# A change to a kernel

A Trainium2 kernel in raw Bass. Each change is traced through the code before it is run; then its result is given, and at the end why.

## The inputs

From the reference program:

~~~python
kernel_name = 'mk_conv_seq_d2_conv_nchw512_610ad9'
~~~

The reference program's inputs, by name, type and shape:

~~~text
x: float32 [8, 512, 32, 32]
L0_conv_norm_w: float32 [512]
L0_conv_norm_b: float32 [512]
L0_conv_qkv_w: float32 [1536, 512]
L0_conv_proj_w: float32 [512, 512]
L0_conv_proj_b: float32 [512]
L1_conv_Wq: float32 [64, 512]
L1_conv_bq: float32 [64]
L1_conv_Wv: float32 [512, 512]
L1_conv_bv: float32 [512]
L1_conv_gamma: float32 [1]
~~~

## The kernel

This version passes the check below. Parts that the changes do not touch are left out, as marked.

~~~python
from contextlib import ExitStack
import numpy as np
import concourse.bass as bass
from concourse import mybir
B, C, N = 8, 512, 1024
P = 128
KT = C // P
ST = N // P
QT = ST // 2
HEADS = 8
D = C // HEADS
HALF = 512
NH = N // HALF
# ... lines 14 to 16 left out
F32 = mybir.dt.float32
# ... lines 18 to 24 left out
TILES = HEADS * ST + NH * ST
MAX_AHEAD = 11
PROLOGUE = (
    ("v", 0), ("v", 1), ("qk", 0, 0), ("qk", 0, 1), ("v", 2), ("max", 0, 0), ("qk", 1, 0), ("max", 0, 1),
# ... lines 29 to 35 stand in the diff
    ("max", HEADS, 3), ("v1a", 4), ("max", HEADS, 4), ("v1b", 4), ("max", HEADS, 5), ("max", HEADS, 6), ("v1a", 5),
    ("max", HEADS, 7), ("v1b", 5), ("v1a", 6), ("v1b", 6), ("v1a", 7), ("s1",), ("v1b", 7),
)
STATS_AT = {0: (0, 1, 2), 1: (3, 4, 5), 2: (6, 7)}
# ... lines 40 to 48 left out
PIECES = tuple(slice(i * P, (i + 1) * P) for i in range(FIRST_PIECES)) + (slice(HALF, 3 * N // 4), slice(3 * N // 4, N))
# ... lines 50 to 59 left out
def units(h, j):
    first = second = None
    if h + 2 < HEADS:
        first = {0: ("qk", h + 2, 0, 3), 4: ("qk", h + 2, 1, 3)}.get(j)
        second = {1: ("qk", h + 2, 1, 0), 2: ("qk", h + 2, 1, 1), 3: ("qk", h + 2, 1, 2)}.get(j)
# ... lines 65 to 67 left out
        what = PROJECT_AT[h, j]
# ... lines 69 to 82 left out
def place(what):
# ... lines 84 to 92 left out
    return {"pv": "acc", "proj": "m0", "den": "s1"}.get(kind) or OUT_PAIRS[what[1]]
def psum_uses():
# ... lines 95 to 101 left out
    for what in PROLOGUE:
        if what[0] not in ("vb", "row"):
# ... lines 104 to 119 left out
    for what in LAYER1:
        if what[0] not in ("v1b", "s1"):
            add(("v1", what[1]) if what[0] == "v1a" else what)
    for n in range(NH):
        add(("den", n))
        for pair in ("acc", *MISC):
            uses[pair].append(("o", n))
# ... lines 127 to 132 stand in the diff
def filling(im, what, pair=None):
    pair = pair or pair_of(what)
    signalled = [w for w in USES[pair] if w[0] != "pv" and (w[0], pair) != ("o", "acc")]
    return im * len(signalled) + signalled.index(what) + 1
def use(im, what, pair=None, done=0):
    pair = pair or pair_of(what)
    return 1 + im * len(USES[pair]) + USES[pair].index(what) + done
def slot_of(h):
# ... lines 141 to 147 stand in the diff
        def sem(name):
            return ctx.enter_context(nc.semaphore(name))
        qk_hl = nc.dram_tensor("qk_hl", [HEADS + 1, P, 2, KT * P], F32, kind="Internal").ap()
        v_hl = nc.dram_tensor("v_hl", [P, 2, KT * C], F32, kind="Internal").ap()
        v1_hl = nc.dram_tensor("v1_hl", [P, 2, KT * C], F32, kind="Internal").ap()
        p_hl = nc.dram_tensor("p_hl", [KT, P, 2, C], F32, kind="Internal").ap()
        rden_row = nc.dram_tensor("rden_row", [2, N], F32, kind="Internal").ap()
        v_size = ST * (HEADS // 2) * 3 * D
        v_shape = [P, v_size + D]
        with ExitStack() as shared:
            hh_f, hl_f = (shared.enter_context(nc.sbuf_tensor(n, [P, N], F32)) for n in ("hh_f", "hl_f"))
            wv_f = shared.enter_context(nc.sbuf_tensor("wv_f", [P, 2, KT, C], F32))
            vl_f = shared.enter_context(nc.sbuf_tensor("vl_f", v_shape, F32))
            x_in = shared.enter_context(nc.sbuf_tensor("x_in", [P, KT, N], F32))
        hh_0 = sb("hh", [P, N], F32R)
        hl_0 = sb("hl", [P, N], F32R)
        w_v = sb("w_v", [P, 2, KT, C], F32R)
        vl = sb("vl", v_shape, F32R)
        x_r = sb("x_r", [P, KT, N], F32R)
        vh = sb("vh", v_shape, F32R)
        x_mid = sb("x_mid", [P, KT, N])
        xh = sb("xh", [P, KT, N], F32R)
        xl = sb("xl", [P, KT, N], F32R)
        w_p_0 = sb("w_p", [P, 2, C], F32R)
        w_p_2 = sb("w_p2", [P, 2, C], F32R)
        w_qk = [sb(f"w_qk{i}", [P, 2, KT, P], F32R) for i in range(2)]
        k_hl = [sb(f"k_hl{i}", [P, N], F32R)[:] for i in range(2)]
        q_hh = [sb(f"q_hh{i}", [P, N], F32R)[:] for i in range(2)]
        q_lm = [sb(f"q_lm{i}", [P, N], F32R)[:] for i in range(2)]
        k_h1 = [sb(f"k_h1{i}", [P, N], F32R) for i in range(2)]
        eh = [sb(f"eh{i}", [P, N], F32R) for i in range(2)]
# ... lines 179 to 185 stand in the diff
        mx = [sb(f"mx{i}", [P, ST], F32R) for i in range(2)]
        cols = sb("cols", [P, 5, KT])
        pb_c, nw_c, nb_c, bv_c, gb_c = (cols[:, i, :] for i in range(5))
        scal = sb("scal", [P, 2])
        bq_c, gamma_c = scal[:, 0:1], scal[:, 1:2]
        stats = sb("stats", [P, KT, NH, 6])
        mv = sb("mv", [P, KT, 2])
        gm = sb("gm", [P, 6, KT])
        mean_c, dev_c, var_c, rstd_c, fac_c, minus_half = (gm[:, i, :] for i in range(6))
# ... lines 195 to 203 stand in the diff
        norm_hi, norm_lo = sem("norm_hi"), sem("norm_lo")
        g_hi, max_ready, row_back = sem("g_hi"), sem("max_ready"), sem("row_back")
        tail_scaled, tail_hi, tail_lo, tail_end_lo = (
            sem(n) for n in ("tail_scaled", "tail_hi", "tail_lo", "tail_end_lo")
        )
        v_hi, mid_hi, mid_lo = sem("v_hi"), sem("mid_hi"), sem("mid_lo")
        wqk_loaded = [sem(f"wqk_loaded{i}") for i in range(2)]
        wv_loaded, wp_loaded, wp_kept, wp1_read = sem("wv_loaded"), sem("wp_loaded"), sem("wp_kept"), sem("wp1_read")
        k_hi, q_hi, q_dup = sem("k_hi"), sem("q_hi"), sem("q_dup")
        qk_twin = [sem(f"qk_twin{i}") for i in range(2)]
        e_hi, e_full, hi_done, pv_done = sem("e_hi"), sem("e_full"), sem("hi_done"), sem("pv_done")
        h_hi, h_lo, h_scaled = sem("h_hi"), sem("h_lo"), sem("h_scaled")
        den_spread, rden_ready, rden_out, rden_back = (
            sem(n) for n in ("den_spread", "rden_ready", "rden_out", "rden_back")
        )
        t1_filled, t1_drained = sem("t1_filled"), sem("t1_drained")
        residual, o_scaled = sem("residual"), sem("o_scaled")
        out_ready, out_done, dve_step = sem("out_ready"), sem("out_done"), sem("dve_step")
        def half(n):
            return slice(n * HALF, (n + 1) * HALF)
        def rows_of(h):
            return slice(D * (h % 2), D * (h % 2) + D)
# ... lines 226 to 244 left out
        def chunk(i):
            return w_v[:, i // 2, 2 * (i % 2) : 2 * (i % 2) + 2, :].rearrange("p k n -> p (k n)")
        for tiles, i in ((k_hl, 0), (q_hh, 1), (q_lm, 2)):
            tiles.append(chunk(i))
        hh = [hh_0[:], x_r[:, 0, :], x_r[:, 2, :], k_hl[0]]
        hl = [hl_0[:], x_r[:, 1, :], x_r[:, 3, :], q_hh[0]]
# ... lines 251 to 305 stand in the diff
                    wqk_loaded[i], 16
                )
            def load_wp(p):
                sp.dma_start(w_p[p].bitcast(F32), p_hl[p]).then_inc(wp_loaded, 16)
            def load_wv(src):
                for part in range(2):
                    sp.dma_start(
                        w_v[:, part].rearrange("p k n -> p (k n)").bitcast(F32), src[:, part]
                    ).then_inc(wv_loaded, 16)
            def load_wv1(part):
                high, low = v1_hl[:, 0], v1_hl[:, 1].rearrange("p (k n) -> p k n", k=KT)
                if part == 0:
                    sp.dma_start(w_v[:, 0].rearrange("p k n -> p (k n)").bitcast(F32), high).then_inc(wv_loaded, 16)
                k = slice(part * KT // 2, (part + 1) * KT // 2)
                sp.dma_start(w_v[:, 1, k, :].bitcast(F32), low[:, k, :]).then_inc(wv_loaded, 16)
# ... lines 321 to 346 left out
            def spread_denominators(b, h):
                sp.wait_ge(drained["acc"], use(b, ("pv", h), done=1))
                r = rows_of(h + 1).start
                sp.dma_start(den_c[:], hf[r : r + 1, :]).then_inc(den_spread, 16)
            def return_inverses(b, h):
# ... lines 352 to 354 left out
                sp.dma_start(
                    hl[set_of(h // 2)][rows_of(h), :].bitcast(F32), rden_row[h % 2 : h % 2 + 1, :].to_broadcast([D, N])
                ).then_inc(rden_back, 16)
            def image(b, image_x, image_out, next_x):
                for h in range(HEADS):
# ... lines 360 to 368 left out
                    if h == 5 and next_x is not None:
# ... lines 370 to 373 left out
                    if h == 1:
                        sp.wait_ge(out_done, 16 + b * NH * 16)
                        sp.dma_start(x_mid[:], image_x).then_inc(mid_loaded, 16)
# ... lines 377 to 386 left out
                if next_x is not None:
                    wait_filled(b, ("out", KT - 1, 1))
                    sp.dma_start(x_in[:], next_x).then_inc(x_loaded, 16)
# ... lines 390 to 393 left out
                if next_x is not None:
                    wait_filled(b, ("v1", ST - 1))
                    load_wv(v_hl)
                for n in range(NH):
                    sp.wait_ge(out_ready, b * NH + n + 1)
# ... lines 399 to 405 stand in the diff
            for b in range(B):
                image(b, x[b], out[b], x[b + 1] if b + 1 < B else None)
                if b + 1 < B:
# ... lines 409 to 411 left out
        def _(pool):
            pool.sem_inc(h_lo, 1)
            nc.gpsimd.memset(minus_half, -0.5)
            nc.gpsimd.memset(ones[:].bitcast(F32), 1.0)
            nc.gpsimd.memset(k_h1[0][:].bitcast(F32), -1.0)
            nc.gpsimd.memset(k_h1[1][:].bitcast(F32), -1.0).then_inc(ones_set, 1)
            pool.wait_ge(ones_set, 1)
# ... lines 419 to 434 stand in the diff
                    high, low = hh[set_of(h // 2)][r, :], hl[set_of(h // 2)][r, :]
                    pool.wait_ge(rden_back, 16 * (b * LAST + h + 1))
                    nc.gpsimd.tensor_tensor(hf[r, :], hf[r, :], low.bitcast(F32), ALU.mult).then_inc(h_scaled, 1)
                    pool.wait_ge(h_scaled, b * LAST + h + 1)
                    pool.wait_ge(h_hi, b * LAST + h + 1)
                    nc.gpsimd.tensor_tensor(low, hf[r, :], high.bitcast(F32), ALU.subtract).then_inc(h_lo, 1)
                    pool.wait_ge(h_lo, 1 + b * LAST + h + 1)
                r = rows_of(LAST)
                for i, c in enumerate(PIECES[:-1]):
                    pool.wait_ge(tail_hi, b * len(PIECES) + i + 1)
                    nc.gpsimd.tensor_tensor(hl[3][r, c], hf[r, c], hh[3][r, c].bitcast(F32), ALU.subtract).then_inc(tail_lo, 1)
                if not last:
                    invert_deviation(b + 1)
                pool.wait_ge(residual, (b + 1) * KT)
                for n in range(NH):
                    for i, m in enumerate(OUT_ORDER):
# ... lines 451 to 455 left out
                        x_part = x_mid[:, m, half(n)]
                        added = nc.gpsimd.tensor_tensor(x_part, outs[m], x_part, ALU.add)
                    added.then_inc(out_ready, 1)
            for b in range(B):
                image(b, b == B - 1)
# ... lines 461 to 471 stand in the diff
            def wait_filled(im, what, pair=None):
                act.wait_ge(filled[pair or pair_of(what)], filling(im, what, pair))
            def split_v(im, j, layer):
                wait_filled(im, (("v", "v1")[layer], j))
                ps = bank[S[j % 2]][:, 0:C]
                if layer:
                    dst, ps = all_v1(vh, j), ps.rearrange("p (m n) -> p m n", m=KT)
                else:
                    dst, ps = heads_v(vh, j), ps.rearrange("p (a c d) -> p a c d", c=2, d=D)
                nc.scalar.activation(dst, ps, ACT.Copy).then_inc(v_hi, 1)
            def split_qk(im, h, n):
                wait_filled(im, ("qk", h, n))
                s, c, ps = slot_of(h), half(n), misc(pair_of(("qk", h, n)))
                nc.scalar.activation(k_hl[s][0:D, c], ps[D:P, :], ACT.Copy).then_inc(k_hi, 1)
                nc.scalar.activation(q_hh[s][0:D, c], ps[0:D, :], ACT.Copy).then_inc(q_hi, 1)
            def twin_q(im, h, n):
                s, c = slot_of(h), half(n)
                act.wait_ge(q_hi, im * HEADS * NH + h * NH + n + 1)
                nc.scalar.activation(q_hh[s][D:P, c], q_hh[s][0:D, c].bitcast(F32), ACT.Copy).then_inc(q_dup, 1)
            def exp_high(b, i, src, width, scale):
                act.wait_ge(hi_done, 1 + b * TILES + max(i - 1, 0))
                nc.scalar.activation(eh[i % 2][:, 0:width], src, ACT.Exp, scale=scale).then_inc(e_hi, 1)
            def exp_full(src, scale):
                nc.scalar.activation(src, src, ACT.Exp, scale=scale).then_inc(e_full, 1)
            def head_exp_high(im, i):
                wait_filled(im, ("s", *divmod(i, ST)))
# ... lines 498 to 523 stand in the diff
                    act.wait_ge(pv_done, 1 + b * TILES + (h + 1) * ST)
                    act.wait_ge(h_lo, 1 + b * LAST + h)
                    nc.scalar.activation(hf[:], bank["acc"][:], ACT.Copy).then_inc(drained["acc"], 1)
                def head_hi(h):
                    act.wait_ge(h_scaled, b * LAST + h + 1)
                    r = rows_of(h)
                    nc.scalar.activation(hh[set_of(h // 2)][r, :], hf[r, :], ACT.Copy).then_inc(h_hi, 1)
                def tail_hi_piece(i):
# ... lines 532 to 536 left out
                    nc.scalar.activation(hh[3][r, c], hf[r, c], ACT.Copy).then_inc(tail_hi, 1)
                for h in range(HEADS):
                    for j in range(ST):
                        i = h * ST + j
                        split = {0: (h + 2, 0), 4: (h + 2, 1)}.get(j) if h + 2 < HEADS else None
# ... lines 542 to 545 left out
                        if split:
                            split_qk(b, *split)
                        if i + 1 < HEADS * ST:
                            head_exp_full(i + 1)
                        if split:
                            twin_q(b, *split)
# ... lines 552 to 555 left out
                def mid_hi_part(m, n):
                    what = ("out", m, n)
                    act.wait_ge(drained[pair_of(what)], use(b, what, done=1))
                    nc.scalar.activation(xh[:, m, half(n)], x_mid[:, m, half(n)], ACT.Copy).then_inc(mid_hi, 1)
# ... lines 560 to 568 left out
                def split_g(n):
                    wait_filled(b, ("g", n))
                    for dst, r in ((q_hh[0], slice(0, P)), (k_h1[0], slice(0, D)), (k_hl[0], slice(0, D))):
                        last_part = nc.scalar.activation(
                            dst[r, half(n)], misc(MISC[n])[r, :], ACT.Identity, bias=bq_c[r, :]
# ... lines 574 to 585 left out
                def copy_outputs():
                    act.wait_ge(pv_done, 1 + b * TILES + (HEADS + 1) * ST)
                    nc.scalar.activation(hh_f[:], bank["acc"][:], ACT.Copy).then_inc(drained["acc"], 1)
                    wait_filled(b, ("den", 0))
                    nc.scalar.activation(hf[:, half(0)], bank["s1"][:, half(0)], ACT.Copy).then_inc(drained["s1"], 1)
                for i in range(NH * ST):
# ... lines 592 to 594 left out
                    for k in RESIDUAL_AT.get(i, ()):
                        act.wait_ge(mid_lo, (b + 1) * NH * KT)
                        nc.scalar.activation(
                            x_mid[:, k, :], x_mid[:, k, :], ACT.Identity, bias=gb_c[:, k : k + 1]
# ... lines 599 to 601 left out
                    if not last:
                        for k in NORM_HI.get(i, ()):
                            norm_hi_part(b + 1, k)
                wait_filled(b, ("den", 1))
                nc.scalar.activation(hf[:, half(0)], bank["s1"][:, half(0)], ACT.Copy).then_inc(drained["s1"], 1)
            for b in range(B):
                image(b, b == B - 1)
                if b + 1 < B:
                    prologue(b + 1, PROLOGUE)
        @block.vector
# ... lines 612 to 630 stand in the diff
            def channel_moments(link, last_stats):
                link(last_stats)
                nc.vector.memset(dev_c, 0.0)
                for k in range(KT):
                    last = nc.vector.bn_aggr(mv[:, k, :], stats[:, k, :, :])
                last.then_inc(stat_ready, 1)
            def group_mean(im, link):
# ... lines 638 to 641 left out
                link(nc.vector.tensor_tensor(dev_c, mv[:, :, 0], mean_c, ALU.subtract))
                link(nc.vector.tensor_tensor(dev_c, dev_c, dev_c, ALU.mult))
                nc.vector.tensor_tensor(dev_c, dev_c, mv[:, :, 1], ALU.add).then_inc(stat_ready, 1)
            def group_variance(im, link):
# ... lines 646 to 648 left out
                link(nc.vector.tensor_tensor(fac_c, rstd_c, nw_c, ALU.mult))
            def norm_y(k):
                c = slice(k, k + 1)
                nc.vector.tensor_scalar(
                    x_in[:, k, :], x_in[:, k, :], mean_c[:, c], fac_c[:, c], ALU.subtract, ALU.mult
                ).then_inc(y_ready, 1)
            def norm_lo_part(im, k):
                dve.wait_ge(norm_hi, im * KT + k + 1)
                nc.vector.scalar_tensor_tensor(
                    out=xl[:, k, :], in0=x_in[:, k, :], scalar=nb_c[:, k : k + 1],
                    in1=xh[:, k, :].bitcast(F32), op0=ALU.add, op1=ALU.subtract,
                ).then_inc(norm_lo, 1)
# ... lines 661 to 664 left out
            def split_v_lo(im, j, layer):
                dve.wait_ge(v_hi, im * 2 * ST + layer * ST + j + 1)
                ps = bank[S[j % 2]][:, 0:C]
                if layer:
                    low, high, ps = all_v1(vl, j), all_v1(vh, j), ps.rearrange("p (m n) -> p m n", m=KT)
                else:
                    low, high = heads_v(vl, j), heads_v(vh, j)
                    ps = ps.rearrange("p (a c d) -> p a c d", c=2, d=D)
                drain(nc.vector.tensor_tensor(low, ps, high.bitcast(F32), ALU.subtract), (("v", "v1")[layer], j))
            def lo_k(im, h, n):
                s, c, ps = slot_of(h), half(n), misc(pair_of(("qk", h, n)))
                dve.wait_ge(k_hi, im * HEADS * NH + h * NH + n + 1)
                nc.vector.tensor_tensor(k_hl[s][D:P, c], ps[D:P, :], k_hl[s][0:D, c].bitcast(F32), ALU.subtract)
            def lo_q(im, h, n):
                s, c, ps = slot_of(h), half(n), misc(pair_of(("qk", h, n)))
                dve.wait_ge(q_hi, im * HEADS * NH + h * NH + n + 1)
                drain(
                    nc.vector.tensor_tensor(q_lm[s][0:D, c], ps[0:D, :], q_hh[s][0:D, c].bitcast(F32), ALU.subtract),
                    ("qk", h, n),
                )
            def row_max(im, h, t, only=None):
                for n, (pair, what) in enumerate(max_uses(h, t)):
# ... lines 687 to 694 left out
            def full_max(im, h, n):
# ... lines 696 to 698 left out
                tiles = slice(n * QT, (n + 1) * QT)
                nc.vector.reduce_max(mx[h % 2][:, tiles], mx_half[h % 2][:, tiles, :], AX_X).then_inc(max_ready, 1)
            def prologue(im, steps):
# ... lines 702 to 707 stand in the diff
                    if what[0] == "max":
# ... lines 709 to 726 stand in the diff
                steps = [0]
                def link(ins):
                    ins.then_inc(dve_step, 1)
                    steps[0] += 1
                    dve.wait_ge(dve_step, b * DVE_LINKS + START_LINKS + steps[0])
                def exp_lo(i, emptied, src, width):
                    dve.wait_ge(e_full, b * TILES + i + 1)
                    dve.wait_ge(pv_done, 1 + b * TILES + max(i - 1, 0))
                    nc.vector.tensor_tensor(
                        el[i % 2][:, 0:width], src, eh[i % 2][:, 0:width].bitcast(F32), ALU.subtract
                    ).then_inc(emptied, 1)
                def head_exp_lo(h, j):
                    exp_lo(h * ST + j, drained[S[j % 2]], bank[S[j % 2]][:], N)
                def add_proj(m, n):
# ... lines 741 to 744 left out
                    x_part = x_mid[:, m, half(n)]
                    drain(
                        nc.vector.scalar_tensor_tensor(
                            out=x_part, in0=misc("m0"), scalar=pb_c[:, m : m + 1], in1=x_part, op0=ALU.add, op1=ALU.add
# ... lines 749 to 754 left out
                def normalise_piece(i):
                    r, den_rows, c = rows_of(LAST), rows_of(LAST + 1), PIECES[i]
                    link(nc.vector.reciprocal(hf[r, c], bank["acc"][den_rows, c]))
                    nc.vector.tensor_tensor(hf[r, c], bank["acc"][r, c], hf[r, c], ALU.mult).then_inc(
                        drained["acc"] if i == len(PIECES) - 1 else tail_scaled, 1
                    )
                for h in range(HEADS):
                    for j in range(ST):
# ... lines 763 to 770 left out
                        if j == 1 and h + 2 < HEADS:
                            lo_q(b, h + 2, 0)
# ... lines 773 to 778 left out
                        if h + 2 < HEADS and j in (0, 4):
                            lo_k(b, h + 2, j // 4)
                        if h + 2 < HEADS and j == 4:
                            lo_q(b, h + 2, 1)
# ... lines 783 to 786 left out
                def add_out(m, n):
                    what = ("out", m, n)
                    wait_filled(b, what)
                    x_part = x_mid[:, m, half(n)]
                    if (m, n) in WHOLE:
                        added = nc.vector.scalar_tensor_tensor(
                            out=x_part, in0=out_bank(m, n), scalar=pb_c[:, m : m + 1], in1=x_part, op0=ALU.add, op1=ALU.add
                        )
                    else:
                        added = nc.vector.tensor_tensor(x_part, out_bank(m, n), x_part, ALU.add)
                    drain(added, what)
                def mid_lo_part(m, n):
                    dve.wait_ge(mid_hi, b * NH * KT + n * KT + m + 1)
                    nc.vector.tensor_tensor(
                        xl[:, m, half(n)], x_mid[:, m, half(n)], xh[:, m, half(n)].bitcast(F32), ALU.subtract
# ... lines 802 to 809 left out
                nc.vector.tensor_tensor(hl[3][r, c], hf[r, c], hh[3][r, c].bitcast(F32), ALU.subtract).then_inc(tail_end_lo, 1)
# ... lines 811 to 815 left out
                def lo_g(n):
                    dve.wait_ge(g_hi, b * NH + n + 1)
                    for dst, r in ((q_lm[0], slice(0, D)), (k_hl[0], slice(D, P))):
                        low = nc.vector.scalar_tensor_tensor(
                            out=dst[r, half(n)], in0=misc(MISC[n])[r, :], scalar=bq_c[r, :],
                            in1=q_hh[0][r, half(n)].bitcast(F32), op0=ALU.add, op1=ALU.subtract,
# ... lines 822 to 834 left out
                def scale_output(n, m):
                    src = out_of(m) if n else outs[m]
                    return nc.vector.scalar_tensor_tensor(
                        out=outs[m], in0=src, scalar=gamma_c, in1=hf[:, half(1)], op0=ALU.mult, op1=ALU.mult
                    )
                for i in range(NH * ST):
                    exp_lo(HEADS * ST + i, t1_drained, bank["s0"][:, half(i % 2)], HALF)
                    if i == ST:
                        for pair in MISC:
                            wait_filled(b, ("o", 0), pair)
                            drain(nc.vector.tensor_copy(hl_f[:, half(MISC.index(pair))], misc(pair)), ("o", 0), pair)
                    if i == INVERT1_AT:
                        dve.wait_ge(drained["s1"], use(b, ("den", 0), done=1))
                        link(nc.vector.reciprocal(hf[:, half(1)], hf[:, half(0)]))
# ... lines 849 to 853 left out
                    if not last:
                        if i == min(STATS_AT):
                            dve.wait_ge(x_loaded, (b + 2) * 16)
                        for k in STATS_AT.get(i, ()):
                            last_stats = statistics(k)
                        if i == max(STATS_AT):
                            channel_moments(link, last_stats)
# ... lines 861 to 864 left out
                        for k in NORM_Y.get(i, ()):
                            norm_y(k)
                        for k in NORM_LO.get(i, ()):
                            norm_lo_part(b + 1, k)
                dve.wait_ge(drained["s1"], use(b, ("den", 1), done=1))
                link(nc.vector.reciprocal(hf[:, half(1)], hf[:, half(0)]))
# ... lines 871 to 880 left out
                assert steps[0] == DVE_LINKS - (4 if last else 0), steps
            for b in range(B):
                image(b, b == B - 1)
                if b + 1 < B:
                    prologue(b + 1, PROLOGUE)
        @block.tensor
# ... lines 887 to 893 stand in the diff
                nc.tensor.matmul(bank["s1"][:, HALF : HALF + KT], grp[:], values, start=True, stop=True).then_inc(
                    grp_filled, 1
                )
# ... lines 897 to 907 left out
            def project_v(im, j, layer, ks=range(KT)):
                what = (("v", "v1")[layer], j)
                if j == 0:
                    pe.wait_ge(wv_loaded, 16 * (5 * im + 3 * layer + 2))
                if 0 in ks:
                    wait_free(im, what)
                t = slice(j * P, (j + 1) * P)
                for k in ks:
                    last = product(
                        bank[S[j % 2]][:, 0:C], (xh[:, k, t], xl[:, k, t]), (w_v[:, 0, k, :], w_v[:, 1, k, :]),
                        k == 0, k == KT - 1,
                    )
                if KT - 1 in ks:
                    fill(last, what)
            def qk_part(im, h, n, k):
                what = ("qk", h, n)
                w = w_qk[h % 2]
                if k == 0:
                    wait_free(im, what)
                    if n == 0:
                        pe.wait_ge(wqk_loaded[h % 2], 16 * (im * (HEADS // 2 + (h + 1) % 2) + h // 2 + 2))
                last = product(
                    misc(place(what)), (w[:, 0, k, :], w[:, 1, k, :]), (xh[:, k, half(n)], xl[:, k, half(n)]),
                    k == 0, k == KT - 1,
                )
                if k == KT - 1:
                    fill(last, what)
            def max_part(im, h, t, only=None):
                s = slot_of(h)
                uses = max_uses(h, t)
                for n in range(NH):
# ... lines 939 to 945 left out
                    elif t == 0:
# ... lines 947 to 951 left out
                    queries = slice(t // QT * HALF + t % QT, (t // QT + 1) * HALF, QT)
# ... lines 953 to 966 left out
            def head_scores(im, h, j):
# ... lines 968 to 970 left out
                    pe.wait_ge(row_back, 16 * NH * (im * (HEADS + 1) + h + 1))
                    pe.wait_ge(qk_twin[h % 2], 16 * (im * (HEADS // 2) + h // 2 + 1))
                for a, (key, n) in enumerate(key_tiles(h, j)):
# ... lines 974 to 984 stand in the diff
                    if what[0] == "vb":
                        project_v(im, what[1], 0, range(KT // 2, KT))
                    if what[0] == "qk":
                        for k in range(KT):
                            qk_part(im, *what[1:], k)
# ... lines 990 to 992 left out
                for k in range(KT - 1):
                    qk_part(im, 2, 0, k)
            def image(b, last_image):
                def head_pv_hi(h, j, a):
# ... lines 997 to 1002 left out
                    moving = eh[i % 2][:, half(a)]
                    nc.tensor.matmul(bank["acc"][:, half(n)], head_v(vh, h, key), moving, start=key == 0, stop=False)
                    last = nc.tensor.matmul(
                        bank["acc"][:, half(n)], head_v(vl, h, key), moving, start=False, stop=False
# ... lines 1007 to 1009 left out
                def head_pv_lo(h, j):
                    i = h * ST + j
                    wait_drained(b, ("s", h, j))
                    for a, (key, n) in enumerate(key_tiles(h, j)):
                        last = nc.tensor.matmul(
                            bank["acc"][:, half(n)], head_v(vh, h, key), el[i % 2][:, half(a)],
# ... lines 1016 to 1018 left out
                def project_pair(ps, p, m, n, start, stop):
                    w, i, c = slice(m * P, (m + 1) * P), set_of(p), half(n)
# ... lines 1021 to 1053 left out
                def unit(work):
                    if work and work[0] == "qk":
                        qk_part(b, *work[1:])
# ... lines 1057 to 1087 left out
                def project_g(n):
                    what = ("g", n)
                    if n == 0:
                        pe.wait_ge(wqk_loaded[0], 16 * (b * (HEADS // 2 + 1) + HEADS // 2 + 2))
# ... lines 1092 to 1100 left out
                def scores1(i):
# ... lines 1102 to 1106 left out
                    scores(HEADS, bank["s0"][:, half(i % 2)], slice(j * P, (j + 1) * P), n).then_inc(t1_filled, 1)
                for what in LAYER1:
                    if what[0] == "g":
                        project_g(what[1])
                    if what[0] == "v1":
                        project_v(b, what[1], 1)
                    if what[0] == "v1a":
                        project_v(b, what[1], 1, range(KT // 2))
                    if what[0] == "v1b":
                        project_v(b, what[1], 1, range(KT // 2, KT))
# ... lines 1117 to 1125 left out
                def pv_hi1(n, j):
                    i = HEADS * ST + n * ST + j
                    pe.wait_ge(e_hi, b * TILES + i + 1)
                    moving = eh[i % 2][:, 0:HALF]
                    for m in OUT_ORDER:
                        if j == 0 and m != 1:
                            wait_free(b, ("o", n), out_pair(m))
                        nc.tensor.matmul(out_of(m), v1_part(vh, j, m), moving, start=j == 0, stop=False)
                        nc.tensor.matmul(out_of(m), v1_part(vl, j, m), moving, start=False, stop=False)
# ... lines 1135 to 1137 left out
                def pv_lo1(n, j):
# ... lines 1139 to 1141 left out
                    moving = el[i % 2][:, 0:HALF]
                    for m in OUT_ORDER:
# ... lines 1144 to 1147 left out
                        last = nc.tensor.matmul(out_of(m), v1_part(vh, j, m), moving, start=False, stop=end)
# ... lines 1149 to 1166 left out
            prologue(0, FIRST_PROLOGUE)
            pe.wait_ge(ones_set, 2)
            for b in range(B):
                image(b, b == B - 1)
                if b + 1 < B:
                    prologue(b + 1, PROLOGUE)
def kernel(x, L0_conv_norm_w, L0_conv_norm_b, L0_conv_qkv_w, L0_conv_proj_w, L0_conv_proj_b, L1_conv_Wq, L1_conv_bq, L1_conv_Wv, L1_conv_bv, L1_conv_gamma):
    import concourse.bacc as bacc
    from concourse.bass_utils import run_bass_kernel_spmd
    def array(a):
        return np.ascontiguousarray(np.asarray(a))
# ... lines 1178 to 1182 left out
    arrays = {
        "x": array(x).reshape(B, C, N),
        "wqk": qkv[:, 0 : 2 * D].reshape(HEADS, 2 * D, KT, P).transpose(3, 0, 2, 1).reshape(P, -1),
        "wv": stationary(qkv[:, 2 * D :].reshape(C, C)).reshape(P, -1),
        "wv1": stationary(L1_conv_Wv).reshape(P, -1),
        "wp": stationary(L0_conv_proj_w).reshape(P, -1),
        "wq1": stationary(np.concatenate([array(L1_conv_Wq)] * 2)).reshape(P, -1),
        "pb": by_channel(L0_conv_proj_b),
        "norm_w": by_channel(L0_conv_norm_w),
        "norm_b": by_channel(L0_conv_norm_b),
        "bv1": by_channel(L1_conv_bv),
# ... lines 1194 to 1200 stand in the diff
    aps = [nc.dram_tensor(n, a.shape, F32, kind="ExternalInput").ap() for n, a in arrays.items()]
    out = nc.dram_tensor("out", (B, C, N), F32, kind="ExternalOutput").ap()
    aps[0], out = (a.rearrange("b (k p) n -> b p k n", p=P) for a in (aps[0], out))
    attention_kernel(nc, *aps, out)
    result = run_bass_kernel_spmd(nc, [arrays], core_ids=[0])
    return result.results[0]["out"].reshape(np.shape(x))
~~~

## The check

Each version is built for the chip and then run in the instruction-level simulator with its race detector on. The run must end, and the outputs must be finite and agree with the reference within bounds. A version can fail by a data race, a semaphore race, a deadlock, NaN or inf, wrong values, a read of memory that it has not written, or a refusal by the build. The simulator fills memory that was never written with NaN and refuses most reads of bytes that still belong to an earlier tile.

## Change 1, to the kernel above

~~~diff
--- before.py
+++ after.py
@@ -29,7 +29,8 @@
     ("v", 3), ("max", 0, 2), ("qk", 1, 1), ("max", 0, 3), ("v", 4), ("max", 0, 4), ("max", 0, 5), ("v", 5),
     ("max", 0, 6), ("max", 0, 7), ("v", 6), ("max", 1, 0), ("va", 7), ("max", 1, 1), ("vb", 7), ("max", 1, 2),
 )
-FIRST_PROLOGUE = PROLOGUE[2:4] + PROLOGUE[0:2] + PROLOGUE[4:]
+FIRST_PROLOGUE = (("qk0",),) + PROLOGUE[0:2] + PROLOGUE[4:]
+SPLIT_AT = {0: (3,), 1: (4,), 2: (5,), 3: (6,), 4: (7,)}
 LAYER1 = (
     ("g", 0), ("v1", 0), ("g", 1), ("v1", 1),
     ("v1a", 2), ("max", HEADS, 0), ("v1b", 2), ("max", HEADS, 1), ("v1a", 3), ("max", HEADS, 2), ("v1b", 3),
@@ -127,6 +128,7 @@
     return uses
 USES = psum_uses()
 START_LINKS = 5
+W2_PIECES = 8
 DVE_LINKS = 12
 def pair_of(what):
     return next(pair for pair in USES if what in USES[pair])
@@ -141,7 +143,7 @@
     return 0 if h == HEADS else h % 3
 def set_of(p):
     return p
-def attention_kernel(nc, x, wqk, wv, wv1, wp, wq1, pb, norm_w, norm_b, bv1, bq1, gamma, group, ident, out):
+def attention_kernel(nc, x, wqk, wv, wv1, wp, wq1, pb, norm_w, norm_b, bv1, bq1, gamma, group, out):
     with ExitStack() as ctx:
         def sb(name, shape, dt=F32):
             return ctx.enter_context(nc.sbuf_tensor(name, shape, dt))
@@ -179,7 +181,6 @@
         el = [sb(f"el{i}", [P, N], F32R) for i in range(2)]
         hf = sb("hf", [P, N])
         den_c, rden_c = sb("den_c", [P, N // P]), sb("rden_c", [P, N // P])
-        eye = sb("eye", [P, P])
         grp = sb("grp", [P, P])
         ones = sb("ones", [P, P], F32R)
         mx_half = [sb(f"mx_half{i}", [P, ST, NH]) for i in range(2)]
@@ -195,9 +196,11 @@
         bank = {n: ctx.enter_context(nc.psum_tensor(f"ps_{n}", [P, N], F32)) for n in ("s0", "s1", "acc", "misc")}
         filled = {n: sem(f"{n}_filled") for n in USES}
         drained = {n: sem(f"{n}_drained") for n in USES}
-        wqk_in, wv_in, w2_in = sem("wqk_in"), sem("wv_in"), sem("w2_in")
+        wqk_in, wv_in, w2_in = sem("wqk_in"), sem("wv_in"), [sem(f"w2_in{i}") for i in range(W2_PIECES)]
+        w2_out = [sem(f"w2_out{i}") for i in range(W2_PIECES)]
+        x_part = [sem(f"x_part{k}") for k in range(KT)]
         w_hi, w_split, w2_hi, w2_split = sem("w_hi"), sem("w_split"), sem("w2_hi"), sem("w2_split")
-        wqk_out, wv_out, w2_out = sem("wqk_out"), sem("wv_out"), sem("w2_out")
+        wqk_out, wv_out = sem("wqk_out"), sem("wv_out")
         consts_in, ones_set, x_loaded, mid_loaded = sem("consts_in"), sem("ones_set"), sem("x_loaded"), sem("mid_loaded")
         stat_ready, grp_filled, mean_taken = sem("stat_ready"), sem("grp_filled"), sem("mean_taken")
         var_ready, rstd_ready, y_ready = sem("var_ready"), sem("rstd_ready"), sem("y_ready")
@@ -251,55 +254,60 @@
         w_p = [w_p_0[:], chunk(3), w_p_2[:], q_lm[0]]
         w_p = [t if len(t.shape) == 3 else t.rearrange("p (a n) -> p a n", a=2) for t in w_p]
         outs = [t[:, half(i)] for t in (hh_f, hl_f) for i in range(NH)]
-        wqk_high, wqk_low, wqk_raw = (t[:, 0 : HEADS * KT * P] for t in (vh, vl, vl_f))
-        wqk_parts = [wqk_high, wqk_low]
-        w2_raw = [x_mid[:, i, :] for i in range(KT)]
-        w2_high = [t[:] for t in (*eh, *el)]
-        wq1_raw, wq1_high = hf[:, half(0)], hf[:, half(1)].bitcast(F32R)
+        wqk_raw = hh_f[:]
+        w2_raw = [*(x_mid[:, i, :] for i in range(KT)), hl_f[:], *(x_mid[:, i, :] for i in range(2)), hf[:, half(0)]]
+        w2_high = [*(t[:] for t in (*eh, *el)), hh_0[:], *(t[:] for t in el), hf[:, half(1)].bitcast(F32R)]
+        w2_src = [
+            *(wqk[:, i * N : (i + 1) * N] for i in range(1, HEADS // 2)), *(wv1[:, i * N : (i + 1) * N] for i in range(2)),
+            *(wp[:, i * N : (i + 1) * N] for i in range(2)), wq1,
+        ]
+        assert len(w2_src) == W2_PIECES
         block = ctx.enter_context(nc.Block())
         @block.sync
         def _(sp):
             sp.sem_inc(out_done, 16)
             sp.sem_inc(wv_loaded, 32)
-            sp.dma_start(wqk_raw, wqk).then_inc(wqk_in, 16)
-            sp.dma_start(x_in[:], x[0]).then_inc(x_loaded, 16)
-            for dst, src in (
-                (cols[:, 0, :], pb), (cols[:, 1, :], norm_w), (cols[:, 2, :], norm_b), (cols[:, 3, :], bv1),
-                (bq_c, bq1), (gamma_c, gamma), (eye[:], ident), (grp[:], group),
-            ):
-                sp.dma_start(dst, src).then_inc(consts_in, 16)
+            for i in range(2):
+                sp.sem_inc(wqk_loaded[i], 32)
+            sp.sem_inc(x_loaded, 16)
+            sp.dma_start(x_in[:, 0, :], x[0][:, 0, :]).then_inc(x_part[0], 16)
+            sp.dma_start(wqk_raw, wqk[:, 0:N]).then_inc(wqk_in, 16)
+            for k in range(1, KT):
+                sp.dma_start(x_in[:, k, :], x[0][:, k, :]).then_inc(x_part[k], 16)
             sp.dma_start(wv_f[:, 1].rearrange("p k n -> p (k n)"), wv).then_inc(wv_in, 16)
-            sp.dma_start(x_mid[:, 0:2, :].rearrange("p k n -> p (k n)"), wv1).then_inc(w2_in, 16)
-            sp.dma_start(x_mid[:, 2:4, :].rearrange("p k n -> p (k n)"), wp).then_inc(w2_in, 16)
-            sp.dma_start(wq1_raw, wq1).then_inc(w2_in, 16)
-            sp.wait_ge(w_split, 1)
-            for h in range(2):
-                for part in range(2):
-                    sp.dma_start(
-                        w_qk[h][:, part].rearrange("p k n -> p (k n)").bitcast(F32),
-                        wqk_parts[part][:, h * KT * P : (h + 1) * KT * P].bitcast(F32),
-                    ).then_inc(wqk_loaded[h], 16)
-            sp.wait_ge(w_split, KT)
-            for part in range(2):
-                sp.dma_start(
-                    qk_hl[0:HEADS, :, part, :].rearrange("h p n -> p h n"),
-                    wqk_parts[part].rearrange("p (h n) -> p h n", h=HEADS).bitcast(F32),
-                ).then_inc(wqk_out, 16)
-            for i in range(KT):
+            def load_piece(i):
+                sp.dma_start(w2_raw[i], w2_src[i]).then_inc(w2_in[i], 16)
+            def store_piece(i):
                 sp.wait_ge(w2_split, i + 1)
                 for part, tile in enumerate((w2_high[i].bitcast(F32), w2_raw[i])):
-                    if i < KT // 2:
-                        dst = v1_hl[:, part, i * N : (i + 1) * N]
-                    else:
-                        t = NH * (i - KT // 2)
+                    if i < 3:
+                        dst = qk_hl[2 * i + 2 : 2 * i + 4, :, part, :].rearrange("h p n -> p h n")
+                        tile = tile.rearrange("p (h n) -> p h n", h=2)
+                    elif i < 5:
+                        dst = v1_hl[:, part, (i - 3) * N : (i - 2) * N]
+                    elif i < 7:
+                        t = NH * (i - 5)
                         dst = p_hl[t : t + NH, :, part, :].rearrange("t p n -> p t n")
                         tile = tile.rearrange("p (t n) -> p t n", t=NH)
-                    sp.dma_start(dst, tile).then_inc(w2_out, 16)
-            sp.wait_ge(w2_split, KT + 1)
-            for part, tile in enumerate((wq1_high.bitcast(F32), wq1_raw)):
-                sp.dma_start(qk_hl[HEADS, :, part, :], tile).then_inc(w2_out, 16)
-            sp.wait_ge(w_split, KT + 1)
+                    else:
+                        dst = qk_hl[HEADS, :, part, :]
+                    sp.dma_start(dst, tile).then_inc(w2_out[i], 16)
+            for i in (0, 1, 2, 3, 4, 7):
+                load_piece(i)
+            for h in range(2):
+                sp.wait_ge(w_split, h + 1)
+                sp.dma_start(qk_hl[h].rearrange("p a (k n) -> p a k n", k=KT), w_qk[h][:].bitcast(F32)).then_inc(wqk_out, 16)
+            store_piece(0)
+            store_piece(1)
+            for i in range(2):
+                sp.wait_ge(w2_out[i], 2 * 16)
+                load_piece(5 + i)
+            for i in range(2, 5):
+                store_piece(i)
+            sp.wait_ge(w_split, 2 + KT)
             sp.dma_start(v_hl.rearrange("p a (k n) -> p a k n", k=KT), w_v[:].bitcast(F32)).then_inc(wv_out, 16)
+            for i in range(5, W2_PIECES):
+                store_piece(i)
             def load_wqk(h):
                 i = h % 2
                 sp.dma_start(w_qk[i][:].bitcast(F32), qk_hl[h].rearrange("p a (k n) -> p a k n", k=KT)).then_inc(
@@ -399,7 +407,8 @@
                     sp.dma_start(image_out[:, :, half(n)], x_mid[:, :, half(n)]).then_inc(out_done, 16)
             sp.wait_ge(wqk_out, 2 * 16)
             prologue(0)
-            sp.wait_ge(w2_out, (2 * KT + 2) * 16)
+            for i in (5, 6):
+                sp.wait_ge(w2_out[i], 2 * 16)
             for p in (0, 2):
                 sp.dma_start(w_p[p].bitcast(F32), p_hl[p]).then_inc(wp_kept, 16)
             sp.wait_ge(wv_out, 16)
@@ -419,16 +428,15 @@
             def invert_deviation(im):
                 pool.wait_ge(var_ready, im + 1)
                 nc.gpsimd.tensor_tensor(rstd_c, var_c, minus_half, ALU.pow).then_inc(rstd_ready, 1)
-            invert_deviation(0)
-            for i, (raw, high) in enumerate((*zip(w2_raw, w2_high), (wq1_raw, wq1_high))):
-                pool.wait_ge(w2_hi, i + 1)
-                nc.gpsimd.tensor_tensor(raw, raw, high.bitcast(F32), ALU.subtract).then_inc(w2_split, 1)
-            pool.wait_ge(wqk_out, 2 * 16)
             for j in range(ST):
                 for tile, value in ((vh, 1.0), (vl, 0.0)):
                     block_of = tile[:, 0:v_size].rearrange("p (j a c d) -> p j a c d", j=ST, a=HEADS // 2, c=3)[:, j, :, 1, :]
                     last_block = nc.gpsimd.memset(block_of.bitcast(F32), value)
             last_block.then_inc(ones_set, 1)
+            invert_deviation(0)
+            for i in range(W2_PIECES):
+                pool.wait_ge(w2_hi, i + 1)
+                nc.gpsimd.tensor_tensor(w2_raw[i], w2_raw[i], w2_high[i].bitcast(F32), ALU.subtract).then_inc(w2_split, 1)
             def image(b, last):
                 for h in range(LAST):
                     r = rows_of(h)
@@ -461,11 +469,20 @@
         @block.scalar
         def _(act):
             act.sem_inc(t1_drained, 1)
+            for dst, src in (
+                (cols[:, 0, :], pb), (cols[:, 1, :], norm_w), (cols[:, 2, :], norm_b), (cols[:, 3, :], bv1),
+                (bq_c, bq1), (gamma_c, gamma), (grp[:], group),
+            ):
+                nc.scalar.dma_start(dst, src).then_inc(consts_in, 16)
             act.wait_ge(wqk_in, 16)
-            for i in range(KT):
-                c = slice(i * N, (i + 1) * N)
-                nc.scalar.activation(wqk_high[:, c], wqk_raw[:, c], ACT.Copy).then_inc(w_hi, 1)
-            act.wait_ge(consts_in, 16 * 8)
+            for h in range(2):
+                c = slice(h * KT * P, (h + 1) * KT * P)
+                nc.scalar.activation(
+                    w_qk[h][:, 0].rearrange("p k n -> p (k n)"), wqk_raw[:, c], ACT.Copy
+                ).then_inc(w_hi, 1)
+            act.wait_ge(wv_in, 16)
+            nc.scalar.activation(w_v[:, 0], wv_f[:, 1], ACT.Copy).then_inc(w_hi, 1)
+            act.wait_ge(consts_in, 16 * 7)
             def norm_hi_part(im, k):
                 act.wait_ge(y_ready, im * KT + k + 1)
                 nc.scalar.activation(xh[:, k, :], x_in[:, k, :], ACT.Identity, bias=nb_c[:, k : k + 1]).then_inc(norm_hi, 1)
@@ -498,26 +515,35 @@
                 exp_high(im, i, bank[S[i % 2]][:], N, SCALE)
             def head_exp_full(i):
                 exp_full(bank[S[i % 2]][:], SCALE)
+            def split_piece(i):
+                act.wait_ge(w2_in[i], 16)
+                if i in (5, 6):
+                    act.wait_ge(w2_out[i - 3], 2 * 16)
+                nc.scalar.activation(w2_high[i], w2_raw[i], ACT.Copy).then_inc(w2_hi, 1)
             def prologue(im, steps):
                 for what in steps:
                     if what[0] in ("v", "vb"):
                         split_v(im, what[1], 0)
+                    if what[0] == "v" and steps is FIRST_PROLOGUE:
+                        for i in SPLIT_AT.get(what[1], ()):
+                            split_piece(i)
+                    if what[0] == "qk0":
+                        for n in range(NH):
+                            split_qk(im, 0, n)
+                            twin_q(im, 0, n)
                     if what[0] == "qk":
                         split_qk(im, *what[1:])
                         twin_q(im, *what[1:])
                 if steps is FIRST_PROLOGUE:
-                    act.wait_ge(w2_out, (2 * KT + 2) * 16)
+                    for i in range(W2_PIECES):
+                        act.wait_ge(w2_out[i], 2 * 16)
                     act.wait_ge(wv_out, 16)
                 head_exp_high(im, 0)
                 head_exp_full(0)
             for k in range(KT):
                 norm_hi_part(0, k)
-            act.wait_ge(wv_in, 16)
-            nc.scalar.activation(w_v[:, 0], wv_f[:, 1], ACT.Copy).then_inc(w_hi, 1)
-            act.wait_ge(w2_in, 3 * 16)
-            for raw, high in (*zip(w2_raw, w2_high), (wq1_raw, wq1_high)):
-                nc.scalar.activation(high, raw, ACT.Copy).then_inc(w2_hi, 1)
-            act.wait_ge(wqk_out, 2 * 16)
+            for i in range(3):
+                split_piece(i)
             prologue(0, FIRST_PROLOGUE)
             def image(b, last):
                 def copy_head(h):
@@ -612,19 +638,11 @@
         def _(dve):
             for n in drained:
                 dve.sem_inc(drained[n], 1)
-            for i in range(KT):
-                c = slice(i * N, (i + 1) * N)
-                dve.wait_ge(w_hi, i + 1)
-                nc.vector.tensor_tensor(
-                    wqk_low[:, c], wqk_raw[:, c], wqk_high[:, c].bitcast(F32), ALU.subtract
-                ).then_inc(w_split, 1)
-            dve.wait_ge(consts_in, 16 * 8)
             first_links = [0]
             def first_link(ins):
                 ins.then_inc(dve_step, 1)
                 first_links[0] += 1
                 dve.wait_ge(dve_step, first_links[0])
-            first_link(nc.vector.tensor_scalar(gb_c, bv_c, gamma_c, None, ALU.mult))
             def statistics(i):
                 k, n = divmod(i, NH)
                 return nc.vector.bn_stats(stats[:, k, n, :], x_in[:, k, half(n)])
@@ -702,6 +720,10 @@
                 for what in steps:
                     if what[0] in ("v", "vb"):
                         split_v_lo(im, what[1], 0)
+                    if what[0] == "qk0":
+                        for n in range(NH):
+                            lo_k(im, 0, n)
+                            lo_q(im, 0, n)
                     if what[0] == "qk":
                         lo_k(im, *what[1:])
                         lo_q(im, *what[1:])
@@ -709,18 +731,32 @@
                         row_max(im, *what[1:])
                         if what[1] == 0 and what[2] % QT == QT - 1:
                             full_max(im, 0, what[2] // QT)
-            dve.wait_ge(x_loaded, 16)
-            for i in range(KT * NH):
-                last_stats = statistics(i)
+            for k in range(KT):
+                dve.wait_ge(x_part[k], 16)
+                for n in range(NH):
+                    last_stats = statistics(k * NH + n)
+                if k == 1:
+                    for h in range(2):
+                        dve.wait_ge(w_hi, h + 1)
+                        nc.vector.tensor_tensor(
+                            w_qk[h][:, 1].rearrange("p k n -> p (k n)"), wqk_raw[:, h * KT * P : (h + 1) * KT * P],
+                            w_qk[h][:, 0].rearrange("p k n -> p (k n)").bitcast(F32), ALU.subtract,
+                        ).then_inc(w_split, 1)
+            dve.wait_ge(consts_in, 16 * 7)
+            first_link(nc.vector.tensor_scalar(gb_c, bv_c, gamma_c, None, ALU.mult))
             channel_moments(first_link, last_stats)
             group_mean(0, first_link)
             group_variance(0, first_link)
             for k in range(KT):
                 norm_y(k)
+                if k:
+                    norm_lo_part(0, k - 1)
+            norm_lo_part(0, KT - 1)
+            dve.wait_ge(w_hi, 3)
             for k in range(KT):
-                norm_lo_part(0, k)
-            dve.wait_ge(w_hi, KT + 1)
-            nc.vector.tensor_tensor(w_v[:, 1], wv_f[:, 1], w_v[:, 0].bitcast(F32), ALU.subtract).then_inc(w_split, 1)
+                nc.vector.tensor_tensor(
+                    w_v[:, 1, k, :], wv_f[:, 1, k, :], w_v[:, 0, k, :].bitcast(F32), ALU.subtract
+                ).then_inc(w_split, 1)
             assert first_links[0] == START_LINKS, first_links
             prologue(0, FIRST_PROLOGUE)
             def image(b, last):
@@ -887,7 +923,7 @@
         def _(pe):
             pe.sem_inc(hi_done, 1)
             pe.sem_inc(pv_done, 1)
-            pe.wait_ge(consts_in, 16 * 8)
+            pe.wait_ge(consts_in, 16 * 7)
             pe.wait_ge(ones_set, 1)
             def group_average(im, which, values):
                 pe.wait_ge(stat_ready, im * 2 + which + 1)
@@ -974,11 +1010,20 @@
                     last = scores(h, bank[S[j % 2]][:, half(a)], slice(key * P, (key + 1) * P), n)
                 fill(last, what)
             def prologue(im, steps):
-                pe.wait_ge(norm_lo, (im + 1) * KT)
+                if steps is PROLOGUE:
+                    pe.wait_ge(norm_lo, (im + 1) * KT)
                 for what in steps:
-                    if what[0] == "v":
-                        if steps is FIRST_PROLOGUE and what[1] == 0:
-                            pe.wait_ge(w_split, KT + 1)
+                    if what[0] == "qk0":
+                        pe.wait_ge(w_split, 2)
+                        for k in range(KT):
+                            pe.wait_ge(norm_lo, k + 1)
+                            for n in range(NH):
+                                qk_part(im, 0, n, k)
+                    if what[0] == "v" and steps is FIRST_PROLOGUE and what[1] == 0:
+                        for k in range(KT):
+                            pe.wait_ge(w_split, 2 + k + 1)
+                            project_v(im, 0, 0, range(k, k + 1))
+                    elif what[0] == "v":
                         project_v(im, what[1], 0)
                     if what[0] == "va":
                         project_v(im, what[1], 0, range(KT // 2))
@@ -1194,7 +1239,6 @@
         "bq1": np.concatenate([array(L1_conv_bq)] * 2).reshape(P, 1),
         "gamma": np.repeat(array(L1_conv_gamma), P).reshape(P, 1),
         "group": np.kron(np.eye(P * GROUPS // C), np.full((C // GROUPS,) * 2, GROUPS / C)).astype(np.float32),
-        "ident": np.eye(P, dtype=np.float32),
     }
     nc = bacc.Bacc("TRN2", target_bir_lowering=False, num_devices=1)
     arrays = {f"in_{n}": array(a) for n, a in arrays.items()}
~~~

### Trace

1. Hunks in order.
 - `FIRST_PROLOGUE` starts with `("qk0",)`; new `SPLIT_AT`.
 - `W2_PIECES = 8`; the `ident` argument, the `eye` tile and the "ident" array go.
 - `w2_in` and `w2_out` become lists of 8; new `x_part[k]` semaphores.
 - `wqk_raw` becomes `hh_f`; `w2_raw`, `w2_high` and `w2_src` get 8 entries over `x_mid`, `hl_f`, `hf`, `eh`, `el`, `hh_0`.
 - SP: `sem_inc` on `wqk_loaded` and `x_loaded`, x by k, staged stores, narrower waits before `w_p`.
 - Pool: memsets of `vh`/`vl` move first, then `invert_deviation(0)`, then 8 subtracts.
 - ACT: constants by DMA, direct splits into `w_qk` and `w_v`, `split_piece`.
 - DVE: stats by k, `w_qk` lows in between, `gb_c` after the stats, norm interleaved, `w_v` lows by k.
 - PE: `qk0` by k over both n, v0 by k.

2. Signature and constants. The dict now ends pb, norm_w, norm_b, bv1, bq1, gamma, group, which matches the parameters. ACT issues 7 constant DMAs, so `consts_in` reaches 112; the DVE, ACT and PE waits are all `16 * 7`. Closed.

3. `wqk_raw = hh_f[:]` shares bytes with `hh_0`, which is `w2_high[4]`. Can ACT's piece 4 overwrite raw weights still being read? Piece 4 runs at v1 in the prologue. ACT has passed `act.wait_ge(y_ready, im * KT + k + 1)`; DVE issues `norm_y` after the two `w_qk` subtracts at k == 1, and the Trainium skill says the VectorE queue is strict FIFO. The reads are finished. Closed.

4. `w_qk` production. ACT waits `wqk_in` 16 and writes highs (`w_hi` 1, 2). DVE waits `w_hi` h+1 and writes lows (`w_split` 1, 2). The slices `wqk_raw[:, 0:512]` and `[:, 512:1024]` are heads 0 and 1. SP waits `w_split` h+1 and stores `[P,2,512]`, giving `wqk_out` 32, which `sp.wait_ge(wqk_out, 2 * 16)` takes before `prologue(0)` and any reload. PE waits `w_split` 2.

5. `wqk_loaded[i]` begins at 32 from SP. The formula gives 32 for h=0 and h=1 and 48 for h=2, so the 48 needs the real DMA. `x_loaded` begins at 16; the next wait is `(b + 2) * 16` = 32 for b=0. The counts agree.

6. `w_v`. ACT writes `w_v[:, 0]` from `wv_f[:, 1]`, `w_hi` 3. DVE waits 3 and subtracts in place, k by k, `w_split` 3 to 6. PE waits `2 + k + 1` = 3, 4, 5, 6; SP waits `2 + KT` = 6. `project_v` with `range(k, k+1)` waits free only at k=0 and fills only at k=3, with start at 0 and stop at 3. Closed.

7. Piece table. Pieces 0-2 are `wqk` columns 1024-4095, heads 2-7, stored at `2*i+2`. Pieces 3, 4 are `wv1` halves at `(i-3)*N`. Pieces 5, 6 are `wp`, t = 0 and 2. Piece 7 is `wq1`, 512 wide in `hf` halves. Shapes match.

8. Reuse of tiles. Piece 5 raw is `x_mid` 0: loaded after `w2_out[0]` 32. Piece 6 raw is `x_mid` 1: after `w2_out[1]`. Piece 5 high is `el[0]`, used by piece 2: ACT waits `w2_out[i - 3]` = `w2_out[2]`. Piece 6 waits `w2_out[3]`. Each reaches 32 only after both stores landed, and has its own semaphore. Closed.

9. Does SP's later `sp.dma_start(x_mid[:], image_x)` race with the stores of pieces 2 and 3 from `x_mid` 2 and 3? SP no longer waits `w2_out[2]` or `[3]`. But `store_piece(5)` waits `w2_split` 6, from Pool after `w2_hi` 6, from ACT after `w2_out[2]`; `store_piece(6)` likewise gives `w2_out[3]`. Pieces 0, 1, 5, 6 are waited directly. Closed by the chain.

10. Readers of the scratch DRAM. Heads 2-5 are covered by SP's waits on `w2_out[0..1]`, `p_hl` by the wait on 5 and 6. Head 6 reloads a `w_qk` slot after head 4's projection in the image, which is behind PE's waits on ACT's exp, and ACT waits all eight `w2_out` before its first exp. Head 8 and `v1_hl` are later still. `hf`, `hh_0`, `hl_0`, `eh` and `el` in the image also follow that ACT wait.

11. Can the new staging deadlock? SP reaches `prologue(0)` only after `store_piece(7)`, hence ACT at v4, hence PE at v4, after max(0,0) to max(0,3) and qk(1,*). Does any of that need SP's `prologue(0)`? qk(1,0) waits `wqk_loaded[1]` 32, already there. `head_scores` carries the waits on `row_back` and `qk_twin`, after the projections in the prologue's `steps`. Some `max_part` waits are left out; the q duplicate that scores use is made by ACT (`twin_q`). The printed lines show no cycle. The load for head 2 is needed only after v7.

12. Order of pieces on ACT: 0, 1, 2 before the prologue, then 3, 4, 5, 6, 7 at v0 to v4; `w2_hi` goes up in index order, matching Pool's `i + 1`. Before piece 5 at v2, SP must store pieces 0, 1 and 2: of `w2_split` these need 3 only. `store_piece(4)` needs ACT at v1. `w_split` 6 needs DVE before its prologue. Pool needs `var_ready` first, which waits for nothing of the pieces. No cycle.

13. `dve_step`. `last_stats.then_inc` is added after `first_link(gb_c...)` was issued, so the bn_stats increment comes first in the stream and the wait for 1 is met by it, not by `gb_c`. Does this harm? `gb_c` is next read by ACT much later; `link(last_stats)` waits for 2, covering both. Both increments come from one FIFO engine in fixed order, so neither wait is ambiguous. The total stays 5 = `START_LINKS`.

14. Norm. `norm_lo(k-1)` waits `norm_hi` ≥ k, itself behind `y_ready` k, so the same-engine read of `x_in` is ordered. PE waits `norm_lo` k+1 before each k of qk0; v0 follows norm_lo 4.

15. `qk0` keeps n=0 and n=1 open together. If both were in one pair, n=1's `wait_free` would hang. The `add` lines are left out; `misc(MISC[n])` for g suggests one pair per n. Distinct halves of `misc` are distinct 2 KiB banks, so starts do not clear each other. ACT and DVE handle n=0 then n=1, keeping the k_hi and q_hi counts.

16. Pool's early memsets of `vh`/`vl` now collide with nothing, since the `wqk` weights, high, low and raw, left `vh`, `vl` and `vl_f`; `ones_set` 2 is still awaited by PE. The name `x_part` is rebound only inside nested functions, so the outer list stays visible. Semaphores grow by 18, and SBUF use shrinks.

17. Weighing: no printed line yields a fault. The riskiest access is the reload of `x_mid` over pieces 2 and 3, closed by `act.wait_ge(w2_out[i - 3], 2 * 16)` through `w2_split`. The remaining risk is hidden `max_part` waits and pair assignment, either of which would hang. The forecast is a pass.

Verdict before the run: it passes the check (chance of passing: 82 in 100).

### Result

The version passed the check. It also gave the right result on a Trainium2 chip.

## Why change 1 passed

A near version failed with a semaphore race:

~~~text
SemaphoreRace: Activation (I-1815) waits for semaphore $130 w2_out >= 96, which can be met by SP (I-83) (incremented it to 80), SP (I-84) (incremented it to 96) and also by SP (I-89) (incremented it to 144), SP (I-90) (incremented it to 160): on hardware the wait may pass after either.
~~~

From that version to this one:

~~~diff
--- before.py
+++ after.py
@@ -198,7 +198,8 @@
         drained = {n: sem(f"{n}_drained") for n in USES}
         wqk_in, wv_in, w2_in = sem("wqk_in"), sem("wv_in"), [sem(f"w2_in{i}") for i in range(W2_PIECES)]
+        w2_out = [sem(f"w2_out{i}") for i in range(W2_PIECES)]
         x_part = [sem(f"x_part{k}") for k in range(KT)]
         w_hi, w_split, w2_hi, w2_split = sem("w_hi"), sem("w_split"), sem("w2_hi"), sem("w2_split")
-        wqk_out, wv_out, w2_out = sem("wqk_out"), sem("wv_out"), sem("w2_out")
+        wqk_out, wv_out = sem("wqk_out"), sem("wv_out")
         consts_in, ones_set, x_loaded, mid_loaded = sem("consts_in"), sem("ones_set"), sem("x_loaded"), sem("mid_loaded")
         stat_ready, grp_filled, mean_taken = sem("stat_ready"), sem("grp_filled"), sem("mean_taken")
@@ -291,5 +292,5 @@
                     else:
                         dst = qk_hl[HEADS, :, part, :]
-                    sp.dma_start(dst, tile).then_inc(w2_out, 16)
+                    sp.dma_start(dst, tile).then_inc(w2_out[i], 16)
             for i in (0, 1, 2, 3, 4, 7):
                 load_piece(i)
@@ -299,7 +300,7 @@
             store_piece(0)
             store_piece(1)
-            sp.wait_ge(w2_out, 2 * 2 * 16)
-            load_piece(5)
-            load_piece(6)
+            for i in range(2):
+                sp.wait_ge(w2_out[i], 2 * 16)
+                load_piece(5 + i)
             for i in range(2, 5):
                 store_piece(i)
@@ -407,5 +408,6 @@
             sp.wait_ge(wqk_out, 2 * 16)
             prologue(0)
-            sp.wait_ge(w2_out, 2 * W2_PIECES * 16)
+            for i in (5, 6):
+                sp.wait_ge(w2_out[i], 2 * 16)
             for p in (0, 2):
                 sp.dma_start(w_p[p].bitcast(F32), p_hl[p]).then_inc(wp_kept, 16)
@@ -517,5 +519,5 @@
                 act.wait_ge(w2_in[i], 16)
                 if i in (5, 6):
-                    act.wait_ge(w2_out, 2 * (i - 2) * 16)
+                    act.wait_ge(w2_out[i - 3], 2 * 16)
                 nc.scalar.activation(w2_high[i], w2_raw[i], ACT.Copy).then_inc(w2_hi, 1)
             def prologue(im, steps):
@@ -534,5 +536,6 @@
                         twin_q(im, *what[1:])
                 if steps is FIRST_PROLOGUE:
-                    act.wait_ge(w2_out, 2 * W2_PIECES * 16)
+                    for i in range(W2_PIECES):
+                        act.wait_ge(w2_out[i], 2 * 16)
                     act.wait_ge(wv_out, 16)
                 head_exp_high(im, 0)
~~~

The easiest place to break is the reuse of `el[0]` and `el[1]`. They hold the highs of pieces 2 and 3 while SP stores them, and `split_piece` writes pieces 5 and 6 there. The line that keeps it right is `act.wait_ge(w2_out[i - 3], 2 * 16)`: each semaphore gets exactly two increments of 16, from one piece's two stores, so 32 means both have landed.

The near version counted all the stores on one `w2_out`. Its ACT wait `2 * (i - 2) * 16` is 96 for piece 5. The message names 80 and 96, which are piece 2's stores, and 144 and 160, which are piece 4's. ACT splits piece 4 before piece 5 and nothing makes SP hold piece 4's stores until piece 2's have landed, so all can be in flight together. The Trainium skill's DMA page states the deciding rule: completion is not FIFO per issuing engine, and in-flight DMAs sharing a semaphore can fill each other's count. Then 96 may be reached with piece 2's high still being read. The message reports the same ambiguity. Whether the near version goes wrong on a chip was not run.

Pieces 2 and 3 are still covered before SP reloads `x_mid`: `store_piece(5)` and `store_piece(6)` wait for Pool's `w2_split`, which follows ACT's waits on `w2_out[2]` and `w2_out[3]`.

The trace in hindsight. The forecast was right. Step 8 decided it: 32 on `w2_out[2]` or `w2_out[3]` comes only from that piece's two stores. Step 9 rightly closed the chain to the `x_mid` reload. Recounted: 18 added semaphores (7 + 7 + 4), 5 start links, `w_split` up to 6, `consts_in` 112. Step 15 rested on left-out lines, guessing the pair assignment, and step 11 left some `max_part` waits open; the pass settles both doubts, as neither hangs.

To carry over. When staging buffers are recycled between DMA stores, check that a wait for one store's completion counts a semaphore that no store left out of the count can raise before the counted stores have landed; a partial count on a shared one does not name which DMA landed.
